# A change to a kernel

A Trainium2 kernel in raw Bass. Each change is traced through the code before it is run; then its result is given, and at the end why.

## The inputs

From the reference program:

~~~python
kernel_name = 'mk_adaln_ffn_d1_seqx_r4_e41378'
_drawn_inputs = setup_inputs
def setup_inputs(seed: int=0):
    np.random.seed(seed)
    _w = jnp.asarray
    def _rec_inputs():
        import jax
        import jax.numpy as jnp
        _rk = jax.random.key(seed)
        x = -7.109e-05 + 0.9999 * jax.random.normal(jax.random.fold_in(_rk, 1), (128, 64, 1024), jnp.float32)
        _lenS = 64 - jax.random.randint(jax.random.fold_in(_rk, 7), (128,), 0, max(1, 64 // 4) + 1, jnp.int32)
        _lenS2 = 64 - jax.random.randint(jax.random.fold_in(_rk, 8), (128,), 0, max(1, 64 // 4) + 1, jnp.int32)
        itok_B_0_15 = jax.random.randint(jax.random.fold_in(_rk, 11), (128,), 0, 16, jnp.int32)
        return (x, itok_B_0_15)
    x, itok_B_0_15 = _rec_inputs()
    def _L0_cond_setup():
        import jax, jax.numpy as jnp
        import numpy as np
        NUM_CONDITIONS = 16
        IN_CH = 64
        OUT_CH = 64
        B = 64
        T = 1024
        key = jax.random.key(seed)
        k_x, k_w, k_c = jax.random.split(key, 3)
        x = jax.random.normal(k_x, (B, IN_CH, T), dtype=jnp.float32)
        bound = float(np.sqrt(6.0 / IN_CH))
        weights = jax.random.uniform(k_w, (NUM_CONDITIONS, IN_CH, OUT_CH), dtype=jnp.float32, minval=-bound, maxval=bound)
        condition = jax.random.randint(k_c, (B,), 0, NUM_CONDITIONS, dtype=jnp.int64)
        return {'x': x, 'weights': weights, 'condition': condition}
    _L0_cond_all = _L0_cond_setup()
    _L0_cond_in = {k: v for k, v in _L0_cond_all.items() if k in ('weights',)}
    del _L0_cond_all
    def _L0_ffn_setup():
        import jax, jax.numpy as jnp
        import numpy as np
        FP8_MAX = 448.0
        EPS = 1e-12
        key = jax.random.key(seed)
        k1, k2 = jax.random.split(key)
        x = jax.random.normal(k1, (4, 512, 1024), dtype=jnp.float32)
        weight = jax.random.normal(k2, (1024, 1024), dtype=jnp.float32) * 0.02
        bias = jnp.zeros((1024,), dtype=jnp.float32)
        return {'x': x, 'weight': weight, 'bias': bias}
    _L0_ffn_all = _L0_ffn_setup()
    _L0_ffn_in = {k: v for k, v in _L0_ffn_all.items() if k in ('weight', 'bias')}
    del _L0_ffn_all
    return {'x': x, 'itok_B_0_15': itok_B_0_15, 'L0_cond_weights': _L0_cond_in['weights'], 'L0_ffn_weight': _L0_ffn_in['weight'], 'L0_ffn_bias': _L0_ffn_in['bias']}
def setup_inputs(seed=0):
    import zlib
    import numpy as np
    out = dict(_drawn_inputs(seed))
    spreads = {'L0_ffn_bias': (0.0, 0.1)}
    factors = {}
    for name, (base, spread) in spreads.items():
        noise = np.random.default_rng([zlib.crc32(name.encode()), seed]).standard_normal(out[name].shape)
        drawn = base * np.exp(spread * noise) if base else spread * noise
        out[name] = jnp.asarray(drawn.astype(out[name].dtype))
    for name, factor in factors.items():
        out[name] = (out[name] * factor).astype(out[name].dtype)
    return out
~~~

## The kernel

This version passes the check below.

~~~python
import concourse.bass as bass
from concourse import mybir
from contextlib import ExitStack
F32 = mybir.dt.float32
F16 = mybir.dt.float16
I16 = mybir.dt.int16
I32 = mybir.dt.int32
ALU = mybir.AluOpType
ACT = mybir.ActivationFunctionType
AX_X = mybir.AxisListType.X
P = 128
BANK = 512
Q_MAX = 448.0
EPS = 1e-12
RING = 8
SELS = 4
SLOTS = 49
TRANSIT = 5
HOLD = 6
def adaln_ffn_kernel(nc: bass.Bass, x, x_half, cond, cond_w, ffn_wt, ffn_b, out):
    B, C, T = x.shape
    D = C
    NCOND = cond_w.shape[1] // D
    _, O = ffn_wt.shape
    PAIRS = B * C // P
    TC = T // P
    HALVES = O // BANK
    TURNS = PAIRS // RING
    GROUPS = PAIRS // SELS
    assert 2 * C == P and NCOND * D == T and T == 2 * BANK and O == HALVES * BANK and TC == 8 and PAIRS == 64
    x_rows = x.rearrange("b c t -> (b c) t")
    out_rows = out.rearrange("b c t -> (b c) t")
    LAST = PAIRS - RING
    PLACED = LAST - 1
    IN_PSUM = (LAST, LAST + 1, PAIRS - 1)
    spilled = [6, 11, 16, 21, 25, 26, 30, 32, 34, 37, 38, 40, 42, 47]
    flipped = list(range(PLACED - 3, PLACED + 1)) + list(range(LAST + 2, PAIRS - 2))
    copied = [p for p in range(PAIRS) if p not in IN_PSUM]
    kept = [p for p in copied if p not in spilled and p not in flipped]
    N_SPILL = len(spilled)
    assert len(kept) + len(flipped) == SLOTS - 2 and not set(spilled) & set(flipped)
    def copies(p):
        return sum(k <= p for k in copied)
    LAST_SEL = 52
    FLIP_W = 5
    selected = list(range(PLACED + 1)) + [PAIRS - 1] + list(range(PLACED + 1, PAIRS - 1))
    W_AT = SLOTS - TC
    W_AT_PAIR = (2, 5, 8, 9, 15, 17, 20, 22)
    W_SCALE_AT = 33
    W_GROUP = 9
    def w_max_at(c):
        return 14 + 2 * c
    def w_clip_at(c):
        return 38 + 2 * c
    def w_free_at(c):
        return 38 + 4 * (c // 2)
    def place_first():
        free = [(0, slot, None) for slot in range(RING, W_AT)]
        free += [(w_free_at(c), W_AT + c, PAIRS + c) for c in range(TC)]
        slot_of, before = {}, {}
        for p in range(PLACED):
            taken = min((f for f in free if f[0] <= p), key=lambda f: f[:2])
            free.remove(taken)
            slot_of[p], before[p] = taken[1:]
            if p in spilled:
                free.append((p + HOLD, taken[1], p))
        return slot_of, before
    slot_of, before = place_first()
    def x_slot(p):
        return SLOTS if p == PAIRS - 1 else p % RING
    def y_slot(p):
        return slot_of[p] if p < PLACED else p % RING
    N_X = 2
    AHEAD = 2
    CYCLE = 16
    CYCLE_AT = AHEAD + 1 + CYCLE
    order = [IN_PSUM[0], IN_PSUM[1], kept[0], IN_PSUM[2]] + kept[1:] + spilled
    for k, p in enumerate(flipped):
        order.insert(20 + 6 * k, p)
    flip_steps = [order.index(p) for p in flipped]
    emptied = [n for n in range(CYCLE_AT - 1, PAIRS) if order[n] in kept]
    back_at = [emptied[j * len(emptied) // N_SPILL] for j in range(N_SPILL)]
    FLIP_ROUND = 11
    FLIP_TURN = 8
    def rounds(n):
        return sum(k not in flip_steps for k in range(n + 1))
    in_x_q = [n for n in range(PAIRS) if n not in flip_steps and n != AHEAD]
    def y_before(n):
        return n if n == AHEAD else n - 1
    def result_before(n):
        return n - 3 if AHEAD < n <= AHEAD + 2 else n - CYCLE if n >= CYCLE_AT else None
    def x_slot2(n):
        if n < N_X:
            return x_slot(order[n])
        return y_slot2(y_before(n)) if result_before(n) is None else x_slot2(result_before(n))
    def y_slot2(n):
        return y_slot2(back_at[spilled.index(order[n])]) if order[n] in spilled else y_slot(order[n])
    def x_count(p):
        return p // RING + (p % RING > 0)
    LAST_PARTS = [slice(0, BANK), slice(BANK, BANK + BANK // 2), slice(BANK + BANK // 2, O)]
    FIRST_PIECES = [(0, 1), (1, 3), (3, TC)]
    with ExitStack() as ctx:
        def sb(name, shape, dt):
            return ctx.enter_context(nc.sbuf_tensor(name, shape, dt))
        def sem(name):
            return ctx.enter_context(nc.semaphore(name))
        slots = sb("slots", [P, SLOTS + 1, T], F32)
        w_qt = sb("w_qt", [P, TC, O], F16)
        w_sel = sb("w_sel", [P, SELS, P], F32)
        x_q = sb("x_q", [P, 2, T], I16)
        cond_in = sb("cond_in", [1, B], I32)
        w_max = sb("w_max", [P, TC], F32)
        y_max = sb("y_max", [P, PAIRS + 1], F32)
        part_max = sb("part_max", [P, 2], F32)
        all_max = sb("all_max", [P, 2], F32)
        scale = sb("scale", [P, 2], F32)
        scal = sb("scal", [P, 3], F32)
        y_dram = nc.dram_tensor("y_dram", [N_SPILL * P, T], F32)
        bias = slots[:, SLOTS, :]
        w_all = slots[:, SLOTS, :].rearrange("p (k d) -> p k d", k=NCOND)
        consts = x_q[:, :, :].rearrange("p b t -> p (b t)").bitcast(F32)
        ident = consts[:, 0:P]
        ones = consts[:, P:2 * P]
        cond_raw = consts[0:1, 2 * P:2 * P + B].bitcast(I32)
        x_q_ahead = w_sel[:, :, :].rearrange("p q d -> p (q d)").bitcast(I16)
        w_pair = consts[:, 3 * P:(3 + FLIP_W) * P].rearrange("p (k d) -> p k d", k=FLIP_W)
        def x_q_of(n):
            return x_q_ahead if n == AHEAD else x_q[:, in_x_q.index(n) % 2, :]
        def staged(k):
            return slots[:, y_slot2(flip_steps[k]), BANK:].bitcast(F16)
        def turned(k):
            return slots[:, y_slot2(flip_steps[k]), 0:BANK].bitcast(F16)
        def w_raw(c):
            return slots[:, W_AT + c, :]
        def w_int(c):
            return w_qt[:, c, :].bitcast(I16)
        ps = ctx.enter_context(nc.psum_tensor("ps", [P, 4, T], F32))
        last_quarter = ps[:, 3, 0:BANK // 2]
        max_rows = [ps[:, buf, 0:P] for buf in (2, 0)]
        unread = [ps[:, buf, BANK:] for buf in (2, 0)]
        def y_at(p):
            return ps[:, 2 + IN_PSUM.index(p) if p in IN_PSUM[:2] else p % 2, :]
        def product_at(n):
            return ps[:, 2 * (n % 2), :]
        s_cond = sem("cond_ready")
        s_wcond = sem("cond_w_loaded")
        s_wload = [sem(f"w_loaded{c}") for c in range(TC)]
        s_xload = [sem(f"x_loaded{r}") for r in range(RING)]
        s_spill = [sem(f"y_spilled{r}") for r in range(TRANSIT)]
        s_xback = [sem(f"x_loaded_again{r}") for r in range(RING)]
        s_yback = [sem(f"y_back{r}") for r in range(4)]
        s_stored = [sem(f"out_stored{r}") for r in range(RING)]
        s_zero = sem("consts_zeroed")
        s_ones = sem("ones_ready")
        s_const = sem("consts_ready")
        s_sel = sem("w_sel_ready")
        s_bias = sem("bias_loaded")
        s_chain = sem("dve_chain")
        s_part = sem("max_of_each_partition")
        s_rows = sem("max_in_all_rows")
        s_scal = sem("scales_ready")
        s_wint = sem("w_rounded")
        s_wclip = sem("w_clipped")
        s_round = sem("y_rounded")
        s_biased = sem("x_plus_bias_ready")
        s_xq = sem("x_q_ready")
        s_xhalf = {p: [sem(f"x{p}_loaded{h}") for h in range(2)] for p in (0, PAIRS - 1)}
        s_yfirst = sem("last_y_first_half_done")
        s_rfirst = sem("first_pieces_rounded")
        s_xqfirst = sem("first_pieces_of_x_q_ready")
        s_flround = sem("flipped_y_rounded")
        s_flclip = sem("flipped_y_clipped")
        s_turned = [sem(f"flipped_y_turned{k}") for k in range(len(flipped))]
        s_warm = sem("array_kept_busy")
        s_y = sem("y_done")
        s_yred = sem("y_reduced")
        s_ycopy = sem("y_copied")
        s_main = sem("product_done")
        s_fin = sem("out_ready")
        block = ctx.enter_context(nc.Block())
        @block.sync
        def _(sp):
            def load_x(p):
                if p in s_xhalf:
                    for h in range(2):
                        half_t = slice(h * BANK, (h + 1) * BANK)
                        sp.dma_start(slots[:, x_slot(p), half_t], x_rows[p * P:(p + 1) * P, half_t]
                                     ).then_inc(s_xhalf[p][h], 16)
                    return
                rows = x_half[flipped.index(p)] if p in flipped else x_rows[p * P:(p + 1) * P, :]
                sp.dma_start(slots[:, p % RING, :], rows).then_inc(s_xload[p % RING], 16)
            def spill(p):
                sp.wait_ge(s_ycopy, 2 + copies(p))
                j = spilled.index(p)
                sp.dma_start(y_dram[j * P:(j + 1) * P, :], slots[:, y_slot(p), :]).then_inc(s_spill[j % TRANSIT], 16)
            sp.dma_start(slots[:, SLOTS, :], cond_w).then_inc(s_wcond, 16)
            for p in range(RING):
                load_x(p)
            for p in range(LAST):
                sp.wait_ge(s_y, RING + p + 1)
                if p < PLACED:
                    load_x(p + RING)
                if p - 1 in spilled:
                    spill(p - 1)
                if p in W_AT_PAIR:
                    c = W_AT_PAIR.index(p)
                    sp.dma_start(w_raw(c), ffn_wt[c * P:(c + 1) * P, :]).then_inc(s_wload[c], 16)
            def load_again(n):
                m = result_before(n)
                if m is None:
                    sp.wait_ge(s_round, rounds(y_before(n)))
                else:
                    sp.wait_ge(s_stored[m % RING], 16 * (m // RING + 1))
                sp.dma_start(slots[:, x_slot2(n), :], x_rows[order[n] * P:(order[n] + 1) * P, :]
                             ).then_inc(s_xback[n % RING], 16)
            def store(n):
                sp.wait_ge(s_fin, 2 + n + 1)
                sp.dma_start(out_rows[order[n] * P:(order[n] + 1) * P, :], slots[:, x_slot2(n), :]
                             ).then_inc(s_stored[n % RING], 16)
            def y_back(j):
                sp.wait_ge(s_round, rounds(back_at[j]))
                sp.dma_start(slots[:, y_slot2(back_at[j]), :], y_dram[j * P:(j + 1) * P, :]).then_inc(s_yback[j % 4], 16)
            sp.wait_ge(s_sel, PAIRS)
            load_x(PAIRS - 1)
            sp.wait_ge(s_y, RING + PAIRS)
            sp.dma_start(bias, ffn_b.rearrange("(a o) -> a o", a=1).broadcast_to([P, O])).then_inc(s_bias, 16)
            load_again(AHEAD)
            loaded = AHEAD + 1
            for n in range(PAIRS - 1):
                if n < AHEAD:
                    store(n)
                ahead = n + 3 if n + 3 < CYCLE_AT else n + 6
                while loaded <= min(ahead, PAIRS - 1):
                    load_again(loaded)
                    loaded += 1
                if n >= AHEAD:
                    store(n)
                if n in back_at:
                    y_back(back_at.index(n))
            for k, part in enumerate(LAST_PARTS):
                sp.wait_ge(s_fin, 2 + PAIRS + k)
                sp.dma_start(out_rows[order[PAIRS - 1] * P:(order[PAIRS - 1] + 1) * P, part],
                             slots[:, x_slot2(PAIRS - 1), part]).then_inc(s_stored[RING - 1], 16)
            for r in range(RING):
                sp.wait_ge(s_stored[r], 16 * (TURNS + (r == RING - 1) * (len(LAST_PARTS) - 1)))
        @block.gpsimd
        def _(pool):
            pool.memset(w_sel[:, :, :], 0.0).then_inc(s_zero, 1)
            pool.memset(ident, 0.0).then_inc(s_zero, 1)
            pool.wait_ge(s_zero, 2)
            pool.affine_select(out=ident, in_=ident, compare_op=ALU.not_equal, fill=1.0, base=0,
                               pattern=[[-1, P]], channel_multiplier=1).then_inc(s_const, 1)
            def place_w(p, h):
                cols = slice(h * D, (h + 1) * D)
                if p in flipped:
                    return slice(0, P), w_pair[:, flipped.index(p) % FLIP_W, cols]
                rows = slice(h * C, (h + 1) * C)
                return rows, w_sel[rows, p % SELS, cols]
            def indices(pairs):
                _, idx = nc.values_load_multi_w_load_instructions(
                    cond_in[0:1, bass.ds(pairs * 4, 4)], engines=[mybir.EngineType.Pool], min_val=0, max_val=NCOND - 1,
                    skip_runtime_bounds_check_because="cond_in is clamped to the table's range")
                return idx
            def take(p, idx):
                for h in range(2):
                    rows, place = place_w(p, h)
                    last = pool.tensor_copy(place, w_all[rows, bass.ds(idx[2 * (p % 2) + h], 1), :]
                                            .rearrange("p a d -> p (a d)"))
                last.then_inc(s_sel, 1)
            def select(group, first=False, chunks=()):
                for q in range(SELS):
                    if q % 2 == 0:
                        idx = indices(group * (SELS // 2) + q // 2)
                    if first and q == 0:
                        pool.wait_ge(s_wcond, 16)
                    pool.wait_ge(s_y, group * SELS + (RING - SELS + q + 1))
                    take(q, idx)
                    if chunks and q % 2 == 1:
                        pool.wait_ge(s_sel, group * SELS + q + 1)
                        if chunks[0] == 0 and q == 1:
                            pool.wait_ge(s_scal, 1)
                        round_w(chunks[q // 2])
                        pool.wait_ge(s_wint, 1 + chunks[q // 2] + 1)
            def round_w(c):
                pool.wait_ge(s_wint, 1 + c)
                pool.tensor_scalar(w_int(c), w_raw(c), scal[:, 0:1], 0.0, ALU.mult, ALU.add).then_inc(s_wint, 1)
            pool.wait_ge(s_const, 1)
            pool.wait_ge(s_cond, 17)
            select(0, first=True)
            with pool.Fori(1, W_GROUP) as group:
                select(group)
            pool.sem_inc(s_wint, 1)
            for k in range(TC // 2):
                select(W_GROUP + k, chunks=(2 * k, 2 * k + 1))
            for p in selected[LAST_SEL:]:
                idx = indices(p // 2)
                done = selected.index(p)
                if (p in flipped) != (selected[done - 1] in flipped):
                    pool.wait_ge(s_sel, done)
                if p in flipped:
                    k = flipped.index(p)
                    if k >= FLIP_W:
                        pool.wait_ge(s_y, RING + flipped[k - FLIP_W] + 1)
                else:
                    user = max(n for n in range(p) if n % SELS == p % SELS and n not in flipped)
                    pool.wait_ge(s_y, RING + user + 1)
                take(p, idx)
        @block.tensor
        def _(pe):
            pe.sem_inc(s_y, RING)
            pe.sem_inc(s_main, 2)
            def spread_max(col):
                pe.wait_ge(s_part, col + 1)
                pe.matmul(max_rows[col], part_max[:, col:col + 1].broadcast_to([P, P]), ident, start=True, stop=True
                          ).then_inc(s_rows, 1)
            def keep_busy(count):
                for _ in range(count):
                    last = pe.matmul(unread[1], w_qt[:, 0, 0:P], w_qt[:, 0, BANK:], start=True, stop=True)
                return last
            def y_of(p):
                pe.wait_ge(s_sel, selected.index(p) + 1)
                if p in copied or p == PAIRS - 1:
                    pe.wait_ge(s_ycopy, copies(p - 1) + 1)
                elif p == IN_PSUM[0]:
                    pe.wait_ge(s_scal, 1)
                if p not in s_xhalf:
                    pe.wait_ge(s_xload[p % RING], 16 * x_count(p))
                if p in flipped:
                    for g in range(2):
                        for h in range(2):
                            rows, cols = slice(g * C, (g + 1) * C), slice(h * D, (h + 1) * D)
                            last = pe.matmul(y_at(p)[cols, g * BANK:(g + 1) * BANK], w_pair[rows, flipped.index(p) % FLIP_W, cols],
                                             slots[rows, p % RING, h * BANK:(h + 1) * BANK], start=True, stop=True,
                                             tile_position=(g * C, h * D))
                    last.then_inc(s_y, 1)
                    return
                for c in range(TC):
                    if p in s_xhalf and c % (TC // 2) == 0:
                        pe.wait_ge(s_xhalf[p][c // (TC // 2)], 16)
                    last = pe.matmul(y_at(p)[:, c * P:(c + 1) * P], slots[:, x_slot(p), c * P:(c + 1) * P],
                                     w_sel[:, p % SELS, :], start=True, stop=True)
                    if p == PAIRS - 1 and c == TC // 2 - 1:
                        last.then_inc(s_yfirst, 1)
                last.then_inc(s_y, 1)
            pe.wait_ge(s_ones, 1)
            for _ in range(10):
                pe.matmul(unread[0][:, 0:P], ones, ones, start=True, stop=True)
            pe.wait_ge(s_const, 1)
            for p in range(PAIRS - 1):
                if p == W_SCALE_AT:
                    spread_max(0)
                y_of(p)
            pe.wait_ge(s_wclip, TC)
            y_of(PAIRS - 1)
            pe.wait_ge(s_ycopy, 2 + len(copied))
            pe.wait_ge(s_yred, 2 + PAIRS - 1)
            keep_busy(5)
            spread_max(1)
            keep_busy(6).then_inc(s_warm, 1)
            def product_half(buf, n, c, weights):
                half_out = slice(n * BANK, (n + 1) * BANK)
                return pe.matmul(product_at(buf)[:, half_out], weights[:, c * P:(c + 1) * P].bitcast(F16),
                                 w_qt[:, c, half_out], start=(c == 0), stop=(c == TC - 1))
            def product_waits(n):
                pe.wait_ge(s_fin, n + 1)
                if n in flip_steps:
                    pe.wait_ge(s_turned[flip_steps.index(n)], 16)
                else:
                    pe.wait_ge(s_xq, rounds(n))
            def product(n):
                product_waits(n)
                weights = turned(flip_steps.index(n)) if n in flip_steps else x_q_of(n)
                for c in range(TC):
                    for half in range(HALVES):
                        last = product_half(n % 2, half, c, weights)
                last.then_inc(s_main, 1)
            pe.wait_ge(s_warm, 1)
            for c in range(TC):
                for k, (first, end) in enumerate(FIRST_PIECES):
                    if c == first and end < TC:
                        pe.wait_ge(s_xqfirst, k + 1)
                    if c == first and end == TC:
                        pe.wait_ge(s_xq, 1)
                for n in range(HALVES):
                    last = product_half(0, n, c, x_q_of(0))
            last.then_inc(s_main, 1)
            for n in range(1, PAIRS - 1):
                product(n)
            product_waits(PAIRS - 1)
            for c in range(TC):
                last = product_half(1, 0, c, x_q_of(PAIRS - 1))
            last.then_inc(s_main, 1)
            for part, bank in zip(LAST_PARTS[1:], (product_at(1)[:, LAST_PARTS[1]], last_quarter)):
                for c in range(TC):
                    last = pe.matmul(bank, x_q_of(PAIRS - 1)[:, c * P:(c + 1) * P].bitcast(F16),
                                     w_qt[:, c, part], start=(c == 0), stop=(c == TC - 1))
                last.then_inc(s_main, 1)
        @block.scalar
        def _(act):
            act.dma_start(cond_raw, cond.rearrange("(a b) -> a b", a=1)).then_inc(s_cond, 16)
            act.sem_inc(s_ycopy, 2)
            for p in copied:
                slot = y_slot(p)
                gone = before.get(p)
                if gone in spilled:
                    j = spilled.index(gone)
                    act.wait_ge(s_spill[j % TRANSIT], 16 * (j // TRANSIT + 1))
                    act.wait_ge(s_yred, 2 + gone + 1)
                elif gone is not None:
                    act.wait_ge(s_wint, 1 + gone - PAIRS + 1)
                if p == copied[-1]:
                    act.wait_ge(s_yred, 2 + p + 1)
                else:
                    act.wait_ge(s_y, RING + p + 1)
                act.activation(slots[:, slot, :], y_at(p), ACT.Copy).then_inc(s_ycopy, 1)
            def round_y(n, y):
                if n in in_x_q[2:]:
                    act.wait_ge(s_main, 2 + in_x_q[in_x_q.index(n) - 2] + 1)
                act.activation(x_q_of(n), y, ACT.Copy, scale=scal[:, 1:2]).then_inc(s_round, 1)
            act.wait_ge(s_scal, 2)
            for n in range(PAIRS):
                if n == 0:
                    for first, end in FIRST_PIECES:
                        piece = slice(first * P, end * P)
                        act.activation(x_q[:, 0, piece], y_at(order[0])[:, piece], ACT.Copy, scale=scal[:, 1:2]
                                       ).then_inc(s_round if end == TC else s_rfirst, 1)
                elif order[n] in IN_PSUM:
                    round_y(n, y_at(order[n]))
                elif n not in flip_steps:
                    if order[n] in spilled:
                        j = spilled.index(order[n])
                        act.wait_ge(s_yback[j % 4], 16 * (j // 4 + 1))
                    round_y(n, slots[:, y_slot2(n), :])
                if n + FLIP_ROUND in flip_steps:
                    k = flip_steps.index(n + FLIP_ROUND)
                    if k == 0:
                        act.wait_ge(s_main, 2 + AHEAD + 1)
                    else:
                        act.wait_ge(s_flclip, k)
                    act.activation(x_q_ahead, slots[:, y_slot2(flip_steps[k]), :], ACT.Copy, scale=scal[:, 1:2]
                                   ).then_inc(s_flround, 1)
                if n + FLIP_TURN in flip_steps:
                    k = flip_steps.index(n + FLIP_TURN)
                    act.wait_ge(s_flclip, k + 1)
                    act.dma_start_transpose(turned(k).rearrange("p (c q) -> p c q", c=TC), staged(k)).then_inc(s_turned[k], 16)
        @block.vector
        def _(dve):
            done = [0]
            def link(ins):
                done[0] += 1
                ins.then_inc(s_chain, 1)
                dve.wait_ge(s_chain, done[0])
            def scales(col):
                dve.wait_ge(s_rows, col + 1)
                link(dve.tensor_reduce(all_max[:, col:col + 1], max_rows[col], axis=AX_X, op=ALU.max))
                link(dve.tensor_scalar(scale[:, col:col + 1], all_max[:, col:col + 1], 1.0 / Q_MAX, EPS,
                                       ALU.mult, ALU.max))
                dve.reciprocal(scal[:, col:col + 1], scale[:, col:col + 1]).then_inc(s_scal, 1)
            dve.memset(ones, 1.0).then_inc(s_ones, 1)
            dve.sem_inc(s_yred, 2)
            dve.sem_inc(s_fin, 2)
            dve.wait_ge(s_cond, 16)
            dve.tensor_scalar(cond_in[:, :], cond_raw, 0.0, float(NCOND - 1), ALU.max, ALU.min).then_inc(s_cond, 1)
            def reduce_y(p, y):
                dve.tensor_reduce(y_max[:, p:p + 1], y, axis=AX_X, op=ALU.max, apply_absolute_value=True
                                  ).then_inc(s_yred, 1)
            for p in range(PAIRS - 1):
                if p in copied[:-1]:
                    dve.wait_ge(s_ycopy, 2 + copies(p))
                    reduce_y(p, slots[:, y_slot(p), :])
                else:
                    dve.wait_ge(s_y, RING + p + 1)
                    reduce_y(p, y_at(p))
                for c in range(TC):
                    if w_max_at(c) == p:
                        dve.wait_ge(s_wload[c], 16)
                        link(dve.tensor_reduce(w_max[:, c:c + 1], w_raw(c), axis=AX_X, op=ALU.max,
                                               apply_absolute_value=True))
                if p == w_max_at(TC):
                    dve.tensor_reduce(part_max[:, 0:1], w_max[:, :], axis=AX_X, op=ALU.max).then_inc(s_part, 1)
                if p == W_SCALE_AT - 1:
                    scales(0)
                for c in range(TC):
                    if w_clip_at(c) == p:
                        dve.wait_ge(s_wint, 1 + c + 1)
                        dve.tensor_scalar(w_qt[:, c, :], w_int(c), -Q_MAX, Q_MAX, ALU.max, ALU.min
                                          ).then_inc(s_wclip, 1)
            p = IN_PSUM[-1]
            for h in range(2):
                if h == 0:
                    dve.wait_ge(s_yfirst, 1)
                else:
                    dve.wait_ge(s_y, RING + p + 1)
                dve.tensor_reduce(y_max[:, p + h:p + h + 1], y_at(p)[:, h * BANK:(h + 1) * BANK], axis=AX_X,
                                  op=ALU.max, apply_absolute_value=True).then_inc(s_yred, 1)
            dve.wait_ge(s_yred, 2 + PAIRS + 1)
            dve.tensor_reduce(part_max[:, 1:2], y_max[:, :], axis=AX_X, op=ALU.max).then_inc(s_part, 1)
            scales(1)
            dve.tensor_tensor(scal[:, 2:3], scale[:, 0:1], scale[:, 1:2], ALU.mult).then_inc(s_scal, 1)
            dve.wait_ge(s_scal, 3)
            def clip(n):
                dve.wait_ge(s_round, rounds(n))
                dve.tensor_scalar(x_q_of(n).bitcast(F16), x_q_of(n), -Q_MAX, Q_MAX, ALU.max, ALU.min
                                  ).then_inc(s_xq, 1)
            def add_bias(n):
                if n >= N_X:
                    dve.wait_ge(s_xback[n % RING], 16 * (n // RING + (n % RING >= N_X)))
                xn = slots[:, x_slot2(n), :]
                dve.tensor_tensor(xn, xn, bias, ALU.add).then_inc(s_biased, 1)
            def finish(n, part=slice(0, O), more=0, product=None):
                dve.wait_ge(s_main, n + 3 + more)
                dve.wait_ge(s_biased, n + 1)
                xn = slots[:, x_slot2(n), part]
                product = product_at(n)[:, part] if product is None else product
                dve.scalar_tensor_tensor(xn, product, scal[:, 2:3], xn, ALU.mult, ALU.add).then_inc(s_fin, 1)
            for k, (first, end) in enumerate(FIRST_PIECES):
                piece = slice(first * P, end * P)
                if end == TC:
                    dve.wait_ge(s_round, 1)
                else:
                    dve.wait_ge(s_rfirst, k + 1)
                dve.tensor_scalar(x_q[:, 0, piece].bitcast(F16), x_q[:, 0, piece], -Q_MAX, Q_MAX, ALU.max, ALU.min
                                  ).then_inc(s_xq if end == TC else s_xqfirst, 1)
            clip(1)
            dve.wait_ge(s_bias, 16)
            add_bias(0)
            for n in range(PAIRS - 2):
                finish(n)
                if n + 2 not in flip_steps:
                    clip(n + 2)
                add_bias(n + 1)
                if n + FLIP_ROUND in flip_steps:
                    dve.wait_ge(s_flround, flip_steps.index(n + FLIP_ROUND) + 1)
                    dve.tensor_scalar(staged(flip_steps.index(n + FLIP_ROUND)), x_q_ahead, -Q_MAX, Q_MAX, ALU.max, ALU.min
                                      ).then_inc(s_flclip, 1)
            add_bias(PAIRS - 1)
            finish(PAIRS - 2)
            for k, part in enumerate(LAST_PARTS):
                finish(PAIRS - 1, part, k, last_quarter if k == 2 else None)
def kernel(x, itok_B_0_15, L0_cond_weights, L0_ffn_weight, L0_ffn_bias):
    import numpy as np
    import concourse.bacc as bacc
    from concourse.bass_utils import run_bass_kernel_spmd
    by_c = np.asarray(L0_cond_weights).transpose(1, 0, 2).reshape(L0_cond_weights.shape[1], -1)
    pairs = np.asarray(x).reshape(-1, 2, x.shape[1], 2, x.shape[2] // 2)[[52, 53, 54, 55, 58, 59, 60, 61]]
    x_half = pairs.transpose(0, 3, 2, 1, 4).reshape(len(pairs), 2 * x.shape[1], x.shape[2])
    inputs = {"x": x, "x_half": x_half, "cond": itok_B_0_15, "cond_w": np.concatenate([by_c, by_c]),
              "ffn_wt": np.asarray(L0_ffn_weight).T, "ffn_b": L0_ffn_bias}
    nc = bacc.Bacc("TRN2", target_bir_lowering=False, num_devices=1, dynamic_dma_scratch_size=512)
    arrays, args = {}, []
    for name, a in inputs.items():
        a = np.ascontiguousarray(a)
        arrays[f"in_{name}"] = a
        args.append(nc.dram_tensor(f"in_{name}", a.shape, mybir.dt.from_np(a.dtype), kind="ExternalInput").ap())
    out = nc.dram_tensor("out", arrays["in_x"].shape, F32, kind="ExternalOutput").ap()
    adaln_ffn_kernel(nc, *args, out)
    result = run_bass_kernel_spmd(nc, [arrays], core_ids=[0])
    return result.results[0]["out"]
~~~

## The check

Each version is built for the chip and then run in the instruction-level simulator with its race detector on. The run must end, and the outputs must be finite and agree with the reference within bounds. A version can fail by a data race, a semaphore race, a deadlock, NaN or inf, wrong values, a read of memory that it has not written, or a refusal by the build. The simulator fills memory that was never written with NaN and refuses most reads of bytes that still belong to an earlier tile. The race detector takes semaphore waits and drains, with what follows from them, as order. Queue order serves between TensorE's matmuls and transposes, except in the row-tile case below; on another engine it does not order a compute instruction's write after an earlier compute instruction's read, whatever the distance. It also counts as data races, when nothing orders them, two engines on one PSUM bank and 32-partition quadrant, reads included; two matmuls from different row tiles of one tiling mode into one bank and quadrant; and two Pool instructions in which different Q7 cores both read or both write the same 16 partitions, the cores being counted from each operand's start partition. A wait on an engine's compute instruction covers its earlier compute instructions. Most reads of SBUF or PSUM bytes last written under another tensor's name are refused, padding included.

## Change 1, to the kernel above

~~~diff
--- before.py
+++ after.py
@@ -168,6 +168,7 @@
         s_yfirst = sem("last_y_first_half_done")
         s_rfirst = sem("first_pieces_rounded")
         s_xqfirst = sem("first_pieces_of_x_q_ready")
+        s_copyfirst = sem("last_copy_first_half_done")
         s_flround = sem("flipped_y_rounded")
         s_flclip = sem("flipped_y_clipped")
         s_turned = [sem(f"flipped_y_turned{k}") for k in range(len(flipped))]
@@ -189,10 +190,6 @@
                     return
                 rows = x_half[flipped.index(p)] if p in flipped else x_rows[p * P:(p + 1) * P, :]
                 sp.dma_start(slots[:, p % RING, :], rows).then_inc(s_xload[p % RING], 16)
-            def spill(p):
-                sp.wait_ge(s_ycopy, 2 + copies(p))
-                j = spilled.index(p)
-                sp.dma_start(y_dram[j * P:(j + 1) * P, :], slots[:, y_slot(p), :]).then_inc(s_spill[j % TRANSIT], 16)
             sp.dma_start(slots[:, SLOTS, :], cond_w).then_inc(s_wcond, 16)
             for p in range(RING):
                 load_x(p)
@@ -200,8 +197,6 @@
                 sp.wait_ge(s_y, RING + p + 1)
                 if p < PLACED:
                     load_x(p + RING)
-                if p - 1 in spilled:
-                    spill(p - 1)
                 if p in W_AT_PAIR:
                     c = W_AT_PAIR.index(p)
                     sp.dma_start(w_raw(c), ffn_wt[c * P:(c + 1) * P, :]).then_inc(s_wload[c], 16)
@@ -352,9 +347,10 @@
                 y_of(p)
             pe.wait_ge(s_wclip, TC)
             y_of(PAIRS - 1)
+            pe.wait_ge(s_yred, 2 + PAIRS - 1)
+            pe.wait_ge(s_copyfirst, 1)
+            keep_busy(3)
             pe.wait_ge(s_ycopy, 2 + len(copied))
-            pe.wait_ge(s_yred, 2 + PAIRS - 1)
-            keep_busy(5)
             spread_max(1)
             keep_busy(6).then_inc(s_warm, 1)
             def product_half(buf, n, c, weights):
@@ -412,7 +408,15 @@
                     act.wait_ge(s_yred, 2 + p + 1)
                 else:
                     act.wait_ge(s_y, RING + p + 1)
-                act.activation(slots[:, slot, :], y_at(p), ACT.Copy).then_inc(s_ycopy, 1)
+                if p == copied[-1]:
+                    act.activation(slots[:, slot, BANK:], y_at(p)[:, BANK:], ACT.Copy).then_inc(s_copyfirst, 1)
+                    act.activation(slots[:, slot, 0:BANK], y_at(p)[:, 0:BANK], ACT.Copy).then_inc(s_ycopy, 1)
+                else:
+                    act.activation(slots[:, slot, :], y_at(p), ACT.Copy).then_inc(s_ycopy, 1)
+                if p in spilled:
+                    j = spilled.index(p)
+                    act.wait_ge(s_ycopy, 2 + copies(p))
+                    act.dma_start(y_dram[j * P:(j + 1) * P, :], slots[:, slot, :]).then_inc(s_spill[j % TRANSIT], 16)
             def round_y(n, y):
                 if n in in_x_q[2:]:
                     act.wait_ge(s_main, 2 + in_x_q[in_x_q.index(n) - 2] + 1)
~~~

### Trace

1. The hunks, in order.
 - Semaphore `s_copyfirst` is added.
 - SP's `spill`, with its wait on `s_ycopy`, is removed, and so is its call in the loop over `LAST`.
 - TensorE: `s_yred` and `s_copyfirst` are waited on first, then `keep_busy(3)` writes `unread[1]`. The wait on full `s_ycopy` now follows it, before `spread_max(1)`. The old `keep_busy(5)` is gone.
 - ScalarE: the last copy is split into halves, upper first. Spills are issued on the ACT queue, incrementing `s_spill`.

2. Semaphore budget. About 80 exist: 8 `w_loaded`, 8 each for x load, x back and stored, 5 spill, 4 y back, 8 turned, 4 x halves and some 27 singles. One more stays below the 256 on the core, of which some are reserved.

3. Which banks does the early `keep_busy(3)` touch? `copied[-1]`: `IN_PSUM` = (56, 57, 63), so it is 62. `y_at(62)` is `ps[:, 0, :]`. `ps` is [P, 4, 1024] fp32, two 2 KiB banks per buffer, so pair 62 lies in banks 0 and 1. `unread[1]` is `ps[:, 0, BANK:]`, bank 1. `max_rows[1]` is bank 0. The first half copy reads `y_at(p)[:, BANK:]`, bank 1, and increments `s_copyfirst`. The second reads bank 0. While it runs, `keep_busy(3)` writes bank 1 only. A swapped half order would have collided; this order does not.

4. Does VectorE still read bank 1 then? For p = 62 it takes the else branch, `reduce_y(p, y_at(p))`, which brings `s_yred` to 2 + 63 = 65. TensorE waits for 2 + 64 - 1 = 65, so that read is complete. Next VectorE reads `y_at(63)`, `ps[:, 1, :]`, banks 2 and 3. No shared bank.

5. `spread_max(1)` writes bank 0. Before it stands `pe.wait_ge(s_ycopy, 2 + len(copied))` = 2 + 61 = 63. The split gives `s_ycopy` once, on the second half, so the total is still 63 and bank 0 has been read. `keep_busy(6)` then writes bank 1 while VectorE's `scales(1)` reads bank 0, disjoint. The operand `w_qt[:, 0, ...]` is covered by `pe.wait_ge(s_wclip, TC)`.

6. Does `y_of(63)` still get its wait? It asks for copies(62) + 1 = 62, meaning 60 copies, through pair 61, which held buffer 1. Pair 62's split leaves that unaffected.

7. Destination of the halves. `y_slot(62)` = 62 % 8 = 6, where x of pair 62 sits. ACT waits on `s_yred` 65, and VectorE had waited on `s_y` for 62, so the matmuls are finished reading. The two writes cover columns 512..1023 and 0..511: the whole row. Later `round_y` reads it after `act.wait_ge(s_scal, 2)`. That follows VectorE's `scales(1)`, `s_rows`, and TensorE's wait on `s_ycopy`, which also covers the earlier upper half.

8. Deadlock? The last copy needs `s_yred` 65, which needs only pair 62's product. TensorE has issued it and `y_of(63)` before stopping at `s_copyfirst`. `y_of(63)` needs copies only through 61. No cycle. A spill's self-wait, `act.wait_ge(s_ycopy, 2 + copies(p))`, is fed by the activation just before: p = 6 gives 9, ACT's own initial 2 plus seven copies.

9. Is the spill's source ordered? The copy into the slot completes before the DMA by that self-wait, for p = 6 (slot 14), 26 and 47 alike. Concurrent VectorE reduction of the slot is another read. The operation is a plain fp32 SBUF to DRAM copy of 128 partitions, legal for HWDGE on ACT, with the increment of 16.

10. Reuse of the spilled slots, `place_first` by hand. Pairs 0..32 take slots 8..40. Pairs 33..39 take those of 6, 11, 16, 21, 25, 26, 30. Pair 40 takes that of 32 (slot 40 beats 41 at time 38). Then 41 and 42 take slots 41 and 42, 43 that of 34, 44 and 45 slots 43 and 44, 46 that of 37, 47 that of 38, 48 that of 40, 49 and 50 slots 45 and 46, 51 that of 42, 52 and 53 slots 47 and 48, 54 that of 47. Each `gone in spilled` case waits on `s_spill[j % TRANSIT]` and `s_yred` before overwriting. All fourteen spills are waited on by ACT.

11. Can that wait be met by other increments? j = 5 (pair 26) shares `s_spill[0]` with j = 0 (pair 6), whose wait for 16 comes at pair 33. Both can be outstanding. The Trainium skill warns that two DMAs on one semaphore can fill each other's counts. In the passing version both also came from one queue, SP, and j = 5 was issued without any wait on j = 0: `spill` waited only on `s_ycopy`, well before ACT reached 33. The move changes the queue, not this relation; both still come from one queue. For j = 10 (pair 38), the wait for j = 5 is at the top of the same trip and its issue at the end, so no new overlap. For j = 11 (pair 40), j = 6's wait is at 39. For j = 13 (pair 47), j = 8's wait is at 43. The set of overlapping pairs is not enlarged. Some risk stays with the detector's treatment of the ACT queue.

12. Does `y_back` on SP now read `y_dram` unordered with ACT-issued writes? It waits on `s_round` for rounds(back_at[j]), with back_at at 18 or later. Rounds are issued on ACT after every `s_spill` wait of step 10, the last being j = 13 for 16 * 3 = 48 at pair 54. Increments reaching `s_spill[3]` are j = 3, 8, 13: exactly 48. The final waits for the other semaphores are j = 10 and 11 for 48, j = 12 for 48, j = 9 for 32. So completion passes ACT to SP by `s_round`.

13. The removed SP waits: did they shield other SP writes? `load_x(p + RING)` overwrites slot p % 8 after `s_y` for p, when its PE reads are done. Weight loads go to slots 41..48, first used there; later y copies into them wait on `s_wint`. The bias load waits on `s_y` for all 64, and x of pair 63 on `s_sel`. In the output phase `load_again(2)` overwrites y's slot only after `s_round`, itself after all spill waits. None rested on `s_ycopy`.

14. Transposes on ACT come after all spills are complete. Plain copies beside a transpose need nothing by the Trainium skill's DMA rules.

15. Weighing. The riskiest new access is `keep_busy(3)` into bank 1 during the last copy; `pe.wait_ge(s_copyfirst, 1)` with the upper half first closes it. The cross-queue `y_dram` read is closed by ACT's `s_spill` waits followed by `s_round`. The shared spill semaphores keep their earlier form. The forecast is that the version passes.

Verdict before the run: it passes the check (chance of passing: 88 in 100).

### Result

The version failed with a semaphore race.

~~~text
SemaphoreRace: Activation (I-3411) waits for semaphore $118 y_spilled0 >= 16, which can be met by Activation (I-3342) (incremented it to 16) and also by Activation (I-3392) (incremented it to 32): on hardware the wait may pass after either.
~~~

## Trying a fix

`y_spilled0` is `s_spill[0]`, and `TRANSIT = 5` gives it to j = 0, 5 and 10. I-3342 is j = 0 (pair 6, to 16); I-3392 is j = 5 (pair 26, to 32). The wait I-3411 for 16 comes at pair 33, whose slot was pair 6's. The change's `act.dma_start` issues j = 5 seven trips earlier, after waiting only on `s_ycopy`, so its increment follows neither that wait nor j = 0's completion. Step 11 saw the pair but dismissed it. On SP, x loads came between the spills, and `s_y` showed them complete; likely their completion on the same queue ordered the first spill. A repair must let no other spill meet a wait. One semaphore per spill does so for all fourteen, without an added wait, where a wait before j = 5 would leave the later sharers to be examined.

~~~diff
--- before.py
+++ after.py
@@ -16,5 +16,5 @@
 SELS = 4
 SLOTS = 49
-TRANSIT = 5
+TRANSIT = 14
 HOLD = 6
 def adaln_ffn_kernel(nc: bass.Bass, x, x_half, cond, cond_w, ffn_wt, ffn_b, out):
~~~

With fourteen spills, `j % TRANSIT` is j and every wait asks for 16 on a semaphore incremented once, so no second spill can meet it. All fourteen waits stand on ScalarE before the rounding that lets `y_back` start. Nine more semaphores bring the kernel to 90, below the 256 on the core, of which some are reserved. The remaining risk is a fault hidden behind this one, in the split copy or the early `keep_busy(3)`; the banks and waits there appear sound. Chance of passing: 88 in 100.

The patched version passed the check.

The run confirms that with a semaphore per spill no wait can be met by another spill, and that the split copy and the early `keep_busy(3)` pass beside it; no run tested those two alone. The patched version was not run on a chip. The patch cures the fault, also for j = 1, 2 and 3 against 6, 7 and 8. It adds no wait and gives up only the sharing, for nine more semaphores.

## Why change 1 failed

An increment that a wait did not count is safe when ordered after the wait or after the counted increments. Before the change, TensorE's `s_xload` waits, carried back to SP by `s_y`, likely gave the second order.

On a chip the hazard is real. The Trainium skill's DMA page says early engine completions of a second DMA can fill the first's count, so slot 14 could be overwritten while still being read. Twenty pairs lie between, so it is unlikely; not run.

The trace in hindsight. Step 11 had the right pair and the right warning, then dismissed it: "The move changes the queue, not this relation". It looked for a direct wait on `s_spill` and missed the indirect one. In the SP loop, `load_x(p + RING)` in later trips follows `spill(6)`, and its completion comes back to SP before `spill(26)`. The ACT queue carries only spills there, none awaited before pair 33.

"The set of overlapping pairs is not enlarged" is therefore false: four pairs become unordered. Step 13 checked what the SP waits shielded for other SP writes, but not what SP's awaited loads gave the spills. The slot walk of step 10 recounts correctly and supplied the wait at 33. Step 15's "The shared spill semaphores keep their earlier form" repeats the error.

To carry over. When DMAs that share a rotating semaphore move to another queue, check which awaited later transfers on the old queue proved the earlier ones complete, and whether the new queue has any before the semaphore is reused, or else whether the reuse follows the wait, as it does for j = 9 to 13.
